# A change to a kernel

A Trainium2 kernel in raw Bass. Each change is traced through the code before it is run; then its result is given, and at the end why.

## The inputs

From the reference program:

~~~python
kernel_name = 'mk_decoder_preln_d1_seqx_r4_f8b758'
~~~

The reference program's inputs, by name, type and shape:

~~~text
x: float32 [16, 128, 256]
ctx_512: float32 [16, 128, 128]
L0_attn_w_qkv: float32 [3072, 256]
L0_attn_w_proj: float32 [256, 1024]
L0_attn_b_proj: float32 [256]
L0_xattn_Wq: float32 [256, 1024]
L0_xattn_Wk: float32 [128, 1024]
L0_xattn_Wv: float32 [128, 1024]
L0_xattn_Wo: float32 [1024, 256]
L0_xattn_bo: float32 [256]
L0_ffn_wi_w: float32 [1024, 256]
L0_ffn_wo_w: float32 [256, 1024]
L0_ffn_lora_As: float32 [8, 16, 256]
L0_ffn_lora_Bs: float32 [8, 1024, 16]
L0_ffn_top_k_indices: int32 [2]
L0_ffn_top_k_values: float32 [2]
~~~

## The kernel

This version passes the check below. Parts that the changes do not touch are left out, as marked.

~~~python
import numpy as np
import concourse.bass as bass
from concourse import mybir
from concourse.alu_op_type import AluOpType as ALU
F32 = mybir.dt.float32
F32R = mybir.dt.float32r
BF16 = mybir.dt.bfloat16
I16 = mybir.dt.int16
I32 = mybir.dt.int32
ACT = mybir.ActivationFunctionType
AX = mybir.AxisListType.X
P = 128
B, NT, D = 16, 128, 256
H, DH = 16, 64
E = H * DH
F = 1024
CTX = 128
RANK = 16
GB = 4
G = B // GB
TOK = GB * NT
KD = D // P
NP = H // 2
NF = F // P
NQ = 4
STEP = 256
QW = E // NQ
FIX = 4096.0
GROW = 1.0 + 2.0 ** -22
LOW = -(8.0 * FIX - 1.0)
EPS = 1e-5
def sbuf_map(nc):
    state = {"at": (nc.sbuf_base + 63) // 64 * 64}
    def place(name, shape, dtype, at=None):
        nbytes = int(np.prod(shape[1:])) * mybir.dt.size(dtype)
        nbytes = (nbytes + 31) // 32 * 32
        if at is None:
            at = state["at"]
            state["at"] = at + nbytes
        return nc.alloc_sbuf_tensor_at(name, list(shape), dtype, offset=at), at, at + nbytes
    return place, state
BLOCKS = 3 * NP
LAG = 3
def build(nc, x, ctxT, wqk, wv, wp, b_proj, wB, bo, wiT, wdT, lora_A, lora_AT, lora_BT, top_i, top_v, out):
    place, mem = sbuf_map(nc)
    def sb(name, shape, dtype, at=None):
        return place(name, shape, dtype, at)[0]
# ... lines 48 to 74 left out
    la0, _, nxt = place("la0", [96, D], F32R, at=nxt)
    merge = sb("merge", [P, TOK], F32, at=s_at)
    o_sgn = sb("o_sgn", [P, TOK], BF16)
    aT_sb = sb("aT_sb", [P, 8, NT], F32)
# ... lines 79 to 107 left out
    cT_raw, _, nxt = place("cT_raw", [P, TOK], F32, at=nxt)
    cT_hi, _, nxt = place("cT_hi", [P, TOK], F32R, at=nxt)
    cT_lo, _, nxt = place("cT_lo", [P, TOK], F32R, at=nxt)
    idx_sb, _, nxt = place("idx_sb", [1, 2], I32, at=nxt)
    assert nxt <= region_p
    cw_raw = sb("cw_raw", [P, 4, F], F32, at=cw_at)
    wi_hi, wi_lo, wi_raw = (w[:, 0:2, :] for w in (cw_hi, cw_lo, cw_raw))
    wd_hi, wd_lo, wd_raw = (w[:, 2:4, :].rearrange("p a (f d) -> p (a f) d", d=D) for w in (cw_hi, cw_lo, cw_raw))
    lb1T, _, nxt = place("lb1T", [96, F], F32R, at=region_p)
    lb2T, _, nxt = place("lb2T", [96, F], F32R, at=nxt)
    laT_hi, _, nxt = place("laT_hi", [P, KD, P], F32R, at=nxt)
# ... lines 119 to 122 left out
    hid0, _, nxt = place("hid0", [P, 2, TOK], F32, at=region_b)
    relu1, _, nxt = place("relu1", [P, TOK], F32, at=nxt)
    hid, _, nxt = place("hid", [P, 2, TOK], F32, at=nxt)
    lowT, _, nxt = place("lowT", [96, TOK], F32R, at=nxt)
    oT2_hi, _, nxt = place("oT2_hi", [P, TOK], F32R, at=nxt)
    oT2_lo, _, nxt = place("oT2_lo", [P, TOK], F32R, at=nxt)
    assert nxt <= region_b + 4 * 4 * E
    tile_hi, tile_lo = (oT2_hi, oT_hi), (oT2_lo, oT_lo)
    assert mem["at"] <= nc.sbuf_usable_end, mem["at"] - nc.sbuf_usable_end
    banks = [nc.alloc_psum_tensor(f"bank{i}", [P, 512], F32) for i in range(8)]
    y_ps = banks[0:2]
    proj_ps = banks[2:4]
    s_ps = banks[4:6]
    t_ps = banks[6]
    o_ps = banks[7]
    one_ps = banks[2]
    pT_ps = (banks[3], banks[6])
    low_ps = banks[2]
    up_ps = banks[4:8]
    def sem(name):
        return nc.alloc_semaphore(name)
    ld_x = [None] + [sem(f"ld_x{g}") for g in range(1, G)]
    ld_x0 = [sem(f"ld_x0_{b}") for b in range(GB)]
    ld_qk = [sem(f"ld_qk{s}") for s in range(NP)]
    ld_v = [sem(f"ld_v{q}") for q in range(NQ)]
    lh_qk = [None] + [sem(f"lh_qk{s}") for s in range(1, NP)]
    lh_v = [None] + [sem(f"lh_v{q}") for q in range(1, NQ)]
    lh_wp, lh_wB, lh_wd = (sem(n) for n in ("lh_wp", "lh_wB", "lh_wd"))
    ld_wp, ld_b, ld_bb, ld_top, out_done = (sem(n) for n in ("ld_wp", "ld_b", "ld_bb", "ld_top", "out_done"))
    ld_wB, ld_ctx, ld_idx = sem("ld_wB"), sem("ld_ctx"), sem("ld_idx")
    ld_wi, ld_wd, ld_la, ld_la0, ld_lb = (sem(n) for n in ("ld_wi", "ld_wd", "ld_la", "ld_la0", "ld_lb"))
    g_warm = sem("g_warm")
    w0_hi, w0_lo, w_lo, wB_done, g_tick = sem("w0_hi"), sem("w0_lo"), sem("w_lo"), sem("wB_done"), sem("g_tick")
    b_chi, b_clo, b_blk, b_q, b_k, b_v = (
        sem(n) for n in ("b_chi", "b_clo", "b_blk", "b_q", "b_k", "b_v"))
    b_S, b_mx, b_nm, b_e, b_rs, b_p, b_T = (sem(n) for n in ("b_S", "b_mx", "b_nm", "b_e", "b_rs", "b_p", "b_T"))
    b_pT, b_av, b_ohi, b_olo, b_pj = (sem(n) for n in ("b_pT", "b_av", "b_ohi", "b_olo", "b_pj"))
    b_z, b_xb, b_x = sem("b_z"), sem("b_xb"), sem("b_x")
    g_la, g_la0, g_lb, cw_done = sem("g_la"), sem("g_la0"), sem("g_lb"), sem("cw_done")
    m_mm, m_out, m_sum, m_hi = (sem(n) for n in ("m_mm", "m_out", "m_sum", "m_hi"))
    c_t, c_thi, c_tlo, c_u, c_u2 = (sem(n) for n in ("c_t", "c_thi", "c_tlo", "c_u", "c_u2"))
    c_g0, c_r1, c_g, c_ghi, c_glo, c_y0, c_dn, c_x = (
        sem(n) for n in ("c_g0", "c_r1", "c_g", "c_ghi", "c_glo", "c_y0", "c_dn", "c_x"))
    g_const, g_rstd, g_pow = sem("g_const"), sem("g_rstd"), sem("g_pow")
    idb = sem("idb")
    ln_bn, ln_mv, ln_xn, ln_T, ln_hi, ln_lo = (sem(n) for n in ("ln_bn", "ln_mv", "ln_xn", "ln_T", "ln_hi", "ln_lo"))
    g_veps = sem("g_veps")
    a_blk, a_sgn, a_ri, a_fx = sem("a_blk"), sem("a_sgn"), sem("a_ri"), sem("a_fx")
    a_S, a_ssgn, a_si, a_clip, a_e = (sem(n) for n in ("a_S", "a_ssgn", "a_si", "a_clip", "a_e"))
    a_rs, a_rsc, a_p, a_T, a_aT = (sem(n) for n in ("a_rs", "a_rsc", "a_p", "a_T", "a_aT"))
    a_av, a_osgn, a_oi, a_ohi, a_olo, a_pj = (sem(n) for n in ("a_av", "a_osgn", "a_oi", "a_ohi", "a_olo", "a_pj"))
    a_z, a_zn, a_zi, a_zf, a_x = (sem(n) for n in ("a_z", "a_zn", "a_zi", "a_zf", "a_x"))
    g_bias = sem("g_bias")
    def wait(eng, s, value):
        if isinstance(value, int) and value <= 0:
            return
        eng.wait_ge(s, value)
    LOW_ORDER = (("qk", 1), ("qk", 2), ("v", 1), ("qk", 3), ("qk", 4), ("v", 2), ("p", 0), ("qk", 5), ("p", 1),
                 ("qk", 6), ("v", 3), ("p", 2), ("qk", 7), ("p", 3))
    def low_count(kind, i):
        return LOW_ORDER.index((kind, i)) + 1
    def low_part(kind, i):
        if kind == "p":
            return (w[:, 2 * i:2 * i + 2, :].rearrange("p a d -> p (a d)") for w in (wp_raw, wp_hi, wp_lo))
        if kind == "v":
            return (w[:, i, :, :].rearrange("p k c -> p (k c)") for w in (wv_raw, wv_hi, wv_lo))
        return (w[:, i, :, :, :].rearrange("p k a c -> p (k a c)") for w in (wqk_raw, wqk_hi, wqk_lo))
# ... lines 190 to 193 left out
    with nc.Block() as block:
        @block.sync
        def _(sp):
            def load_x(g):
                sp.dma_start(x_sb[:, g * GB:(g + 1) * GB, :],
                             x[g * GB:(g + 1) * GB].rearrange("b p d -> p b d")).then_inc(ld_x[g], 16)
# ... lines 200 to 250 left out
        def _(pool):
            def load_high(kind, i):
                if kind == "v":
                    nc.gpsimd.dma_start(wv_hi[:, i, :, :], wv[:, i, :, :]).then_inc(lh_v[i], 16)
                elif kind == "qk":
                    nc.gpsimd.dma_start(wqk_hi[:, i, :, :, :], wqk[:, i, :, :, :]).then_inc(lh_qk[i], 16)
                elif i == 0:
                    nc.gpsimd.dma_start(wp_hi[:, :, :], wp).then_inc(lh_wp, 16)
            def minus_high(lo, raw, hi, width):
                for c in range(0, width, STEP):
                    last = nc.gpsimd.tensor_tensor(lo[:, c:c + STEP], raw[:, c:c + STEP], hi[:, c:c + STEP].bitcast(F32),
                                                   ALU.subtract)
                return last
            def make_low(kind, i):
                raw_in, hi_in = {"qk": (ld_qk, lh_qk), "v": (ld_v, lh_v), "p": ((ld_wp,) * 4, (lh_wp,) * 4)}[kind]
                pool.wait_ge(raw_in[i], 16)
                pool.wait_ge(hi_in[i], 16)
                raw, hi, lo = low_part(kind, i)
                minus_high(lo, raw, hi, 512).then_inc(w_lo, 1)
# ... lines 270 to 278 left out
            def inv_std(n, scaled=False):
# ... lines 280 to 289 left out
                i.then_inc(g_rstd, 1)
            def a_weights(n, half):
                wait(pool, a_rs, n + 1)
                wait(pool, a_p, n - 1)
                nc.gpsimd.tensor_tensor(rsc[:, half, :], rsum[:, half, :], growth[:, :], ALU.mult).then_inc(a_rsc, 1)
                wait(pool, a_T, n - 1)
                wait(pool, a_rsc, n + 1)
                nc.gpsimd.sem_inc(g_tick, 1)
                for t in range(8):
                    i = nc.gpsimd.tensor_scalar(p_int[:, half, t, :], e_sb[:, half, t, :], rsc[:, half, t:t + 1], -0.5,
                                                ALU.mult, ALU.add)
                i.then_inc(a_p, 1)
            def a_limited(g, j):
                wait(pool, a_z, 2 * (g - 1) + j + 1)
                if j == 1:
                    wait(pool, a_zi, 2 * (g - 1) + 1)
                nc.gpsimd.sem_inc(g_tick, 1)
                nc.gpsimd.tensor_scalar(near[:, :], raw_b[:, j * TOK:(j + 1) * TOK], 0.5, -0.5, ALU.min,
                                        ALU.max).then_inc(a_zn, 1)
# ... lines 309 to 320 left out
            def a_slot(g, s, first=False, last=False):
                if first and s == 4:
                    inv_std(g + 1, scaled=True)
                if not (first and s == 0):
                    a_weights(NP * g + s - 1, (s - 1) % 2)
                if not first and s == 1:
                    inv_std(g + 1, scaled=True)
                if first and s == 5:
                    pool.wait_ge(ld_b, 16)
                    nc.gpsimd.tensor_scalar(bias_a[:, :], bias_a[:, :], FIX, 0.0, ALU.mult, ALU.add).then_inc(g_bias, 1)
                    pool.wait_ge(g_bias, 1)
                if not first and s == 3:
                    a_limited(g, 0)
                if not first and s == 4:
                    a_limited(g, 1)
                if not first and s in (4, 5):
                    a_add_rows(g, s - 4)
                if last and s == 6:
                    pool.wait_ge(ld_ctx, 16)
                    nc.gpsimd.tensor_copy(cT_hi[:, :], cT_raw[:, :]).then_inc(b_chi, 1)
                    pool.wait_ge(b_chi, 1)
                    minus_high(cT_lo, cT_raw, cT_hi, TOK).then_inc(b_clo, 1)
                if not first and s in (0, 2):
                    chunk = 2 * (g - 1) + s // 2
                    raw, hi, lo = (w[:, bass.ds(chunk, 1), :].rearrange("p a e -> p (a e)") for w in (wB_raw, wB_hi, wB_lo))
                    minus_high(lo, raw, hi, E).then_inc(wB_done, 1)
# ... lines 347 to 375 left out
            a_weights(NP * G - 1, 1)
            def b_weights(n, half):
                wait(pool, b_rs, n + 1)
                wait(pool, b_T, n - 1)
                nc.gpsimd.sem_inc(g_tick, 1)
                for t in range(8):
                    i = nc.gpsimd.tensor_scalar(p_f[:, half, t, :], e_sb[:, half, t, :], rsum[:, half, t:t + 1], 0.0, ALU.mult, ALU.add)
                i.then_inc(b_p, 1)
            def b_add_bias(g, j):
                if j == 0:
                    wait(pool, ln_xn, G + g + 1)
                    if isinstance(g, int):
                        pool.wait_ge(ld_bb, 16)
                nc.gpsimd.sem_inc(g_tick, 1)
                for b in range(2):
                    xx = x_sb[:, bass.ds(g * GB + 2 * j + b, 1), :].rearrange("p a d -> p (a d)")
                    i = nc.gpsimd.tensor_tensor(xx, xx, bias_b[:, :], ALU.add)
                i.then_inc(b_xb, 1)
            def b_add_rows(g, j):
                wait(pool, b_z, 2 * (g - 1) + j + 1)
                wait(pool, b_xb, 2 * g)
                nc.gpsimd.sem_inc(g_tick, 1)
                for b in range(2):
                    xx = x_sb[:, bass.ds((g - 1) * GB + 2 * j + b, 1), :].rearrange("p a d -> p (a d)")
                    i = nc.gpsimd.tensor_tensor(xx, xx, raw_b[:, j * TOK + b * D:j * TOK + (b + 1) * D], ALU.add)
                i.then_inc(b_x, 1)
            def merge_chunk(c):
                return slice(c // 2, c // 2 + 1), slice(TOK * (c % 2), TOK * (c % 2) + TOK)
            def merged_sum(c):
                pool.wait_ge(m_out, c + 1)
                kt, cols = merge_chunk(c)
                w = cw_raw[:, kt, cols].rearrange("p a f -> p (a f)")
                for col in range(0, TOK, STEP):
                    i = nc.gpsimd.tensor_tensor(w[:, col:col + STEP], w[:, col:col + STEP], merge[:, col:col + STEP], ALU.add)
                i.then_inc(m_sum, 1)
            def merged_low(c):
                pool.wait_ge(m_hi, c + 1)
                kt, cols = merge_chunk(c)
                lo, raw, hi = (w[:, kt, cols].rearrange("p a f -> p (a f)") for w in (cw_lo, cw_raw, cw_hi))
                i = minus_high(lo, raw, hi, TOK)
                if c % 2 == 1:
                    i.then_inc(cw_done, 1)
            def b_slot(g, s, first=False, merging=False):
                if not (first and s == 0):
                    b_weights(NP * g + s - 1, (s - 1) % 2)
                if s == 4:
                    inv_std(G + g + 1)
                if first and s == 3:
                    a_limited(G, 0)
                if first and s == 5:
                    a_limited(G, 1)
                if first and s in (5, 7):
                    a_add_rows(G, (s - 5) // 2)
                if s == 2 and not first and not merging:
                    pool.wait_ge(ld_wd, 16)
                    pool.wait_ge(lh_wd, 16)
                    raw, hi, lo = (w[:, bass.ds(g, 1), :].rearrange("p a f -> p (a f)") for w in (cw_raw, cw_hi, cw_lo))
                    minus_high(lo, raw, hi, F).then_inc(cw_done, 1)
                if s in (0, 1):
                    b_add_bias(g, s)
                if not first and s in (4, 5):
                    b_add_rows(g, s - 4)
                if merging:
                    if s == 0:
                        pool.wait_ge(ld_lb, 16 * 6)
                        pool.wait_ge(g_lb, 2)
                        nc.gpsimd.tensor_copy(lb1T[:, :], lb_raw[:, :]).then_inc(g_lb, 1)
                    if s == 1:
                        pool.wait_ge(g_lb, 3)
                        pool.wait_ge(b_xb, 4)
                        for c in range(0, F, STEP):
                            i = nc.gpsimd.tensor_tensor(lb1T[64:96, c:c + STEP], lb_raw[64:96, c:c + STEP],
                                                        lb1T[64:96, c:c + STEP].bitcast(F32), ALU.subtract)
                        i.then_inc(g_lb, 1)
                        pool.wait_ge(g_lb, 4)
                    if s == 2:
                        nc.gpsimd.tensor_scalar(lb2T[:, :], lb1T[:, :].bitcast(F32), lora_sign[:, 0:1], 0.0, ALU.mult,
                                                ALU.add).then_inc(g_lb, 1)
                    if s in (3, 4, 5, 6):
                        merged_sum(s - 3)
                    if s in (4, 5, 6, 7):
                        merged_low(s - 4)
            for s in range(NP):
# ... lines 459 to 461 left out
                if s == 6:
# ... lines 463 to 471 left out
                    pool.wait_ge(ld_la0, 16 * 3)
                    nc.gpsimd.tensor_copy(la0[:, :], la0_raw[:, :]).then_inc(g_la0, 1)
                    pool.wait_ge(g_la0, 2)
                    nc.gpsimd.tensor_tensor(la0[32:64, :], la0_raw[32:64, :], la0[32:64, :].bitcast(F32),
# ... lines 476 to 501 left out
        def _(pe):
            def split3(out_, w_pair, m_pair, first, last, **kw):
                (wh, wl), (mh, ml) = w_pair, m_pair
                pe.matmul(out_, wl, mh, start=first, stop=False, **kw)
                pe.matmul(out_, wh, ml, start=False, stop=False, **kw)
                return pe.matmul(out_, wh, mh, start=False, stop=last, **kw)
            pe.wait_ge(g_warm, 1)
            def keep_busy(count):
                for _ in range(count):
                    pe.matmul(t_ps[:, :], s_sgn[:, 0, 0:P], s_sgn[:, 0, :], start=True, stop=True)
            keep_busy(26)
            pe.wait_ge(g_const, 6)
            def normed_T(n, prev_reads):
                wait(pe, ln_xn, n + 1)
                prev_reads()
                for kt in range(KD):
                    for b in range(GB):
                        last = pe.transpose(proj_ps[kt][:, b * P:(b + 1) * P], xn[:, b, kt * P:(kt + 1) * P],
                                            ident[:, :])
                    last.then_inc(ln_T, 1)
            def a_block_free(g, m):
                if m < 2:
                    wait(pe, ln_lo, 2 * g + 1 + m)
                else:
                    wait(pe, a_ri, BLOCKS * g + m - 1)
            def a_block(g, m, weights):
                a_block_free(g, m)
                for kt in range(KD):
                    if m == 0 and kt == 1:
                        wait(pe, ln_lo, 2 * g + 2)
                    last = split3(proj_ps[m % 2][:, :], [w[:, kt, :] for w in weights],
                                  [t[:, kt, :] for t in (xnT_hi, xnT_lo)], kt == 0, kt == KD - 1)
                last.then_inc(a_blk, 1)
            def a_rows(g, s):
                m = 3 * s + 2
                a_block_free(g, m)
                for i in range(2):
                    b = 2 * (s % 2) + i
                    for kt in range(KD):
                        last = split3(proj_ps[m % 2][:, i * QW:(i + 1) * QW],
                                      [t[:, kt, b * P:(b + 1) * P] for t in (xnT_hi, xnT_lo)],
                                      [w[:, s // 2, kt, :] for w in (wv_hi, wv_lo)], i == 0 and kt == 0, kt == KD - 1,
                                      skip_group_check=True)
                last.then_inc(a_blk, 1)
            def a_transpose(n, half):
                wait(pe, a_p, n + 1)
                wait(pe, a_aT, n)
                for t in range(8):
                    last = pe.transpose(t_ps[:, t * 64:(t + 1) * 64].bitcast(BF16),
                                        p_int[:, half, t, :].bitcast(BF16), ident_b[:, :])
                last.then_inc(a_T, 1)
            def a_attend(n, p, v_count):
                wait(pe, a_aT, n + 1)
                wait(pe, a_fx, v_count)
                wait(pe, a_oi, n)
                for b in range(GB):
                    for hh in range(2):
                        h0 = (2 * p + hh) * DH
                        last = pe.matmul(o_ps[hh * DH:(hh + 1) * DH, b * P:(b + 1) * P], v_sb[:, b, h0:h0 + DH],
                                         aT_sb[:, GB * hh + b, :], start=True, stop=True)
                last.then_inc(a_av, 1)
# ... lines 563 to 584 left out
            def a_slot(g, s, first=False):
                n = NP * g + s
                lagged = not (first and s < LAG)
                if lagged:
                    a_transpose(n - LAG, (s - LAG) % 2)
                if first and s > 0:
                    wait(pe, w_lo, low_count("qk", s))
                for i in range(2):
                    a_block(g, 3 * s + i, [w[:, s, :, i, :] for w in (wqk_hi, wqk_lo)])
                def project(batches=range(GB)):
                    if not (first and s <= LAG):
                        p = (s - LAG - 1) % NP
                        if first:
                            wait(pe, w_lo, low_count("p", p // 2))
                        project_out(n - LAG - 1, p, a_olo, a_pj, (wp_hi, wp_lo), (a_z, 2 * g), batches)
                project(range(GB) if s < NP - 1 else (0, 1, 2))
                if first and s == 0:
                    wait(pe, w0_lo, 2)
                elif first and s % 2 == 0:
                    wait(pe, w_lo, low_count("v", s // 2))
                a_rows(g, s)
                if s == NP - 1:
                    project((3,))
                if lagged:
                    p = (s - LAG) % NP
                    gg = g if s >= LAG else g - 1
                    a_attend(n - LAG, p, BLOCKS * gg + 6 * (p // 2) + 6)
                if s == NP - 1:
                    normed_T(g + 1, lambda: wait(pe, a_ri, BLOCKS * (g + 1)))
                a_scores(n, s, BLOCKS * g + 3 * s + 2)
# ... lines 615 to 617 left out
            pe.wait_ge(idb, 1)
            for s in range(NP):
                a_slot(0, s, first=True)
            with pe.Fori(1, G) as g:
                for s in range(NP):
                    a_slot(g, s)
            pe.wait_ge(wB_done, 6)
            def b_block(g, s, what):
                if what == "q":
                    wait(pe, ln_lo, 2 * (G + g) + 2)
                    wait(pe, b_k, NP * g + s)
                    for kt in range(KD):
                        last = split3(one_ps[:, :], [w[kt][:, s * P:(s + 1) * P] for w in (wq_hi, wq_lo)],
                                      [t[:, kt, :] for t in (xnT_hi, xnT_lo)], kt == 0, kt == KD - 1)
                elif what == "k":
                    wait(pe, b_v, NP * g + s + 1)
                    last = split3(one_ps[:, :], [w[:, s * P:(s + 1) * P] for w in (wk_hi, wk_lo)],
                                  [t[:, :] for t in (cT_hi, cT_lo)], True, True)
                else:
                    wait(pe, b_q, NP * g + s + 1)
                    if s == 0:
                        wait(pe, b_clo, g + 1)
                    col = QW * (s // 2)
                    for i in range(2):
                        b = 2 * (s % 2) + i
                        last = split3(one_ps[:, i * QW:(i + 1) * QW], [t[:, b * P:(b + 1) * P] for t in (cT_hi, cT_lo)],
                                      [w[:, col:col + QW] for w in (wvB_hi, wvB_lo)], i == 0, True,
                                      skip_group_check=True)
                last.then_inc(b_blk, 1)
            def b_transpose(n, half):
                wait(pe, b_p, n + 1)
                if isinstance(n, int) and n == 0:
                    wait(pe, a_aT, NP * G)
                wait(pe, b_pT, n)
                for hh in range(2):
                    for b in range(GB):
                        last = pe.transpose(pT_ps[hh][:, b * P:(b + 1) * P], p_f[:, half, GB * hh + b, :], ident[:, :])
                last.then_inc(b_T, 1)
            def b_attend(n, p, v_count):
                wait(pe, b_pT, n + 1)
                wait(pe, b_v, v_count)
                if isinstance(n, int) and n == 0:
                    wait(pe, a_oi, NP * G)
                wait(pe, b_olo, n)
                for b in range(GB):
                    for hh in range(2):
                        h0 = (2 * p + hh) * DH
                        last = pe.matmul(o_ps[hh * DH:(hh + 1) * DH, b * P:(b + 1) * P], v_sb[:, b, h0:h0 + DH],
                                         aT_sb[:, GB * hh + b, :], start=True, stop=True)
                last.then_inc(b_av, 1)
            def b_scores(g, n, s):
                wait(pe, b_q, n + 1)
                wait(pe, b_k, n + 1)
                if isinstance(n, int) and n == 0:
                    wait(pe, a_si, 2 * NP * G)
                wait(pe, b_e, n)
                for b in range(GB):
                    for hh in range(2):
                        last = pe.matmul(s_ps[hh][:, b * P:(b + 1) * P],
                                         q_sb[hh * DH:(hh + 1) * DH, s % 2, b * P:(b + 1) * P],
                                         k_sb[hh * DH:(hh + 1) * DH, s % 2, b * P:(b + 1) * P],
                                         start=True, stop=True)
                        if b == GB - 1:
                            last.then_inc(b_S, 1)
            def b_merge(c):
                if c == 0:
                    pe.wait_ge(g_la0, 3)
                    pe.wait_ge(g_lb, 4)
                kt, half = c // 2, c % 2
                pe.matmul(pT_ps[0][:, :], la0[:, kt * P:(kt + 1) * P], lb1T[:, half * TOK:(half + 1) * TOK],
                          start=True, stop=True).then_inc(m_mm, 1)
            def b_slot(g, s, first=False, drain=False, merging=False):
                n = NP * g + s
                lagged = not (first and s < LAG) and not (drain and s >= LAG)
                def transposes():
                    if merging and s in (4, 5, 6, 7):
                        pe.wait_ge(m_out, s - 3)
                    if first and s < LAG:
                        a_transpose(NP * G + s - LAG, (s - LAG) % 2)
                    if lagged:
                        if s == 0:
                            wait(pe, ln_lo, 2 * (G + g) + 2)
                        b_transpose(n - LAG, (s - LAG) % 2)
                def project(batches=range(GB)):
                    p = (s - LAG - 1) % NP
                    if first and s <= LAG:
                        project_out(NP * G + s - LAG - 1, p, a_olo, a_pj, (wp_hi, wp_lo), None, batches)
                    else:
                        project_out(n - LAG - 1, p, b_olo, b_pj, (wo_hi, wo_lo),
                                    (a_z, 2 * G) if first else (b_z, 2 * g), batches)
                def attend():
                    if first and s < LAG:
                        p = NP + s - LAG
                        a_attend(NP * G + s - LAG, p, BLOCKS * (G - 1) + 6 * (p // 2) + 6)
                    if lagged:
                        p = (s - LAG) % NP
                        gg = g if s >= LAG else g - 1
                        b_attend(n - LAG, p, NP * gg + 2 * (p // 2) + 2)
                if drain:
# ... lines 717 to 719 left out
                    elif s < LAG:
                        c_up(0, s - 1)
                    project()
                    attend()
                    return
                if s == 0:
                    project((0, 1))
                    transposes()
                    b_block(g, s, "q")
                    b_block(g, s, "v")
                    project((2, 3))
                    if first:
                        attend()
                    b_block(g, s, "k")
                else:
                    b_block(g, s, "q")
                    transposes()
                    b_block(g, s, "v")
                    project()
                    if merging and s in (3, 4, 5, 6):
                        wait(pe, b_pT, n - LAG + 1)
                        b_merge(s - 3)
                    b_block(g, s, "k")
                if not (first and s == 0):
                    attend()
                if s == NP - 1:
                    def free():
                        wait(pe, b_k, n + 1)
                        wait(pe, b_pT, n - LAG + 1)
                    normed_T(G + g + 1, free)
                b_scores(g, n, s)
            for s in range(NP):
                b_slot(0, s, first=True)
            for s in range(NP):
                b_slot(1, s, merging=True)
            with pe.Fori(2, G) as g:
                for s in range(NP):
                    b_slot(g, s)
            def c_low(g, first):
                wait(pe, ln_lo, 2 * (2 * G + g) + 2)
                if first:
                    pe.wait_ge(cw_done, 5)
                    pe.wait_ge(b_k, NP * G)
                for kt in range(KD):
                    last = split3(low_ps[:, :], [w[:, kt, :] for w in (laT_hi, laT_lo)],
                                  [t[:, kt, :] for t in (xnT_hi, xnT_lo)], kt == 0, kt == KD - 1)
                last.then_inc(c_t, 1)
            def c_up(g, s):
                if isinstance(g, int) and g == 0:
                    pe.wait_ge(*(((b_e, NP * G),) * 2 + ((b_pT, NP * G), (b_olo, NP * G)))[s % 4])
                wait(pe, c_r1, NF * g + s - 3)
                for kt in range(KD):
                    last = split3(up_ps[s % 4][:, :], [w[:, kt, s * P:(s + 1) * P] for w in (wi_hi, wi_lo)],
                                  [t[:, kt, :] for t in (xnT_hi, xnT_lo)], kt == 0, kt == KD - 1)
                last.then_inc(c_u, 1)
            def c_low_rank(g, p, n):
                wait(pe, c_g0, n + 1)
                if p == 0:
                    wait(pe, c_tlo, g + 1)
                pe.matmul(up_ps[p % 4][:, :], lb2T[:, p * P:(p + 1) * P], lowT[:, :], start=False, stop=True,
                          skip_group_check=True).then_inc(c_u2, 1)
            for s in range(LAG):
                b_slot(G, s, drain=True)
            def c_slot(g, s, first=False, last=False, drain=False):
                n = NF * g + s
                if not drain and s > (2 if first else 0):
                    c_up(g, s)
                if s == NF - 1 and not last:
# ... lines 788 to 790 left out
                if not (first and s < 3):
# ... lines 792 to 797 left out
                    for b in range(GB):
                        last = split3(y_ps[b // 2][:, (b % 2) * D:(b % 2 + 1) * D],
                                      [t[p % 2][:, b * P:(b + 1) * P] for t in (tile_hi, tile_lo)],
                                      [w[:, p, :] for w in (wd_hi, wd_lo)], p == 0 and b % 2 == 0, p == NF - 1,
# ... lines 802 to 823 left out
        def _(act):
# ... lines 825 to 827 left out
            for kind, raw_in in (("qk", ld_qk[0]), ("v", ld_v[0])):
                act.wait_ge(raw_in, 16)
                raw, hi, _ = low_part(kind, 0)
                nc.scalar.copy(hi, raw).then_inc(w0_hi, 1)
            def xnT_high(n):
                for kt in range(KD):
                    wait(act, ln_T, 2 * n + kt + 1)
                    nc.scalar.copy(xnT_hi[:, kt, :], proj_ps[kt][:, :]).then_inc(ln_hi, 1)
            def sign_of(g, m):
                wait(act, a_blk, BLOCKS * g + m + 1)
                wait(act, a_ri, BLOCKS * g + m - 1)
                nc.scalar.activation(sgn[:, m % 2, :], proj_ps[m % 2][:, :], ACT.Sign).then_inc(a_sgn, 1)
            def a_weightsT(n):
                wait(act, a_T, n + 1)
                wait(act, a_av, n)
                nc.scalar.activation(aT_sb[:, :, :].rearrange("p a t -> p (a t)"), t_ps[:, :].bitcast(I16),
                                     ACT.Copy, scale=GROW / FIX).then_inc(a_aT, 1)
            def a_exp(n, half, i):
                if i == 0:
                    wait(act, a_p, n - 1)
                    wait(act, a_rs, n)
                wait(act, a_clip, 2 * n + 1 + i)
                for j in range(4):
                    t = 4 * i + j
                    last = nc.scalar.activation(e_sb[:, half, t, :], si[:, i, j * P:(j + 1) * P], ACT.Exp,
                                                scale=1.0 / FIX, accum_out=sums[:, t:t + 1])
                last.then_inc(a_e, 1)
            def a_out_sign(n):
                wait(act, a_av, n + 1)
                wait(act, a_oi, n)
                nc.scalar.activation(o_sgn[:, :], o_ps[:, :], ACT.Sign).then_inc(a_osgn, 1)
            def a_out_high(n):
                wait(act, a_oi, n + 1)
                wait(act, a_pj, n)
                nc.scalar.copy(oT_hi[:, :], oi[:, :]).then_inc(a_ohi, 1)
            def a_slot(g, s, first=False):
                n = NP * g + s
                lagged = not (first and s < LAG)
                if lagged:
                    a_weightsT(n - LAG)
                sign_of(g, 3 * s)
                sign_of(g, 3 * s + 1)
                if not (first and s == 0):
                    a_exp(n - 1, (s - 1) % 2, 0)
                sign_of(g, 3 * s + 2)
                if lagged:
                    a_out_sign(n - LAG)
                if s == NP - 1:
                    xnT_high(g + 1)
                if not (first and s == 0):
                    a_exp(n - 1, (s - 1) % 2, 1)
                if lagged:
                    a_out_high(n - LAG)
                for i in range(2):
                    wait(act, a_S, 2 * n + i + 1)
                    wait(act, a_si, 2 * n + i - 1)
                    nc.scalar.activation(s_sgn[:, i, :], s_ps[i][:, :], ACT.Sign).then_inc(a_ssgn, 1)
# ... lines 885 to 890 left out
            def b_y_out(g):
                wait(act, b_pj, NP * g)
                if isinstance(g, int) and g == G:
                    wait(act, b_x, 2 * g - 2)
                else:
                    wait(act, b_xb, 2 * g + 1)
                for j in range(2):
                    nc.scalar.copy(raw_b[:, j * TOK:(j + 1) * TOK], y_ps[j][:, :]).then_inc(b_z, 1)
            def merged_high(c):
                act.wait_ge(m_sum, c + 1)
                kt, half = c // 2, c % 2
                nc.scalar.copy(cw_hi[:, kt, half * TOK:(half + 1) * TOK],
                               cw_raw[:, kt, half * TOK:(half + 1) * TOK]).then_inc(m_hi, 1)
            def b_slot(g, s, first=False, drain=False, merging=False):
                n = NP * g + s
                lagged = not (first and s < LAG) and not (drain and s >= LAG)
                if not drain:
                    if s == 0 and not first:
                        wait(act, ld_ctx, 16 * (g + 1))
                        wait(act, b_blk, BLOCKS * g)
                        nc.scalar.copy(cT_hi[:, :], cT_raw[:, :]).then_inc(b_chi, 1)
                    if first and s == 0:
                        a_weightsT(NP * G - LAG)
                    wait(act, b_S, 2 * n - 2)
                    wait(act, b_blk, BLOCKS * g + 3 * s + 1)
                    if first and s < 2:
                        wait(act, a_S, 2 * (NP * G + s) - 2)
                    nc.scalar.copy(q_sb[:, s % 2, :], one_ps[:, :]).then_inc(b_q, 1)
                if first and 0 < s < LAG:
                    a_weightsT(NP * G + s - LAG)
                if first and s == 0:
                    a_exp(NP * G - 1, 1, 0)
                    a_exp(NP * G - 1, 1, 1)
                if (not (first and s == 0)) and not (drain and s >= 1):
                    if first and s in (1, 2):
                        wait(act, a_p, NP * G - 2 + s)
                    wait(act, b_p, n - 2)
                    wait(act, b_rs, n - 1)
                    for hh in range(2):
                        wait(act, b_nm, 2 * n - 1 + hh)
                        for t in range(GB * hh, GB * hh + GB):
                            last = nc.scalar.activation(e_sb[:, (s - 1) % 2, t, :], s_ps[hh][:, (t % 4) * P:(t % 4 + 1) * P], ACT.Exp,
                                                        bias=neg_max[:, t:t + 1], scale=DH ** -0.5,
                                                        accum_out=sums[:, t:t + 1])
                    last.then_inc(b_e, 1)
                if s == LAG and not first:
                    b_y_out(g)
                if merging and s in (3, 4, 5, 6):
                    act.wait_ge(m_mm, s - 2)
                    wait(act, m_sum, s - 3)
                    nc.scalar.copy(merge[:, :], pT_ps[0][:, :]).then_inc(m_out, 1)
                if s == NP - 1 and not drain:
                    xnT_high(G + g + 1)
                if first and s < LAG:
                    a_out_sign(NP * G + s - LAG)
                    a_out_high(NP * G + s - LAG)
                if lagged:
                    wait(act, b_av, n - LAG + 1)
                    if first and s == LAG:
                        wait(act, a_pj, NP * G)
                    wait(act, b_pj, n - LAG)
                    nc.scalar.copy(oT_hi[:, :], o_ps[:, :]).then_inc(b_ohi, 1)
                if merging and s in (4, 5, 6, 7):
                    merged_high(s - 4)
            for s in range(NP):
                b_slot(0, s, first=True)
# ... lines 957 to 961 left out
            def c_low_high(g):
                wait(act, c_t, g + 1)
                nc.scalar.copy(lowT[:, :], low_ps[0:96, :]).then_inc(c_thi, 1)
            for s in range(LAG):
                b_slot(G, s, drain=True)
                if s == 0:
                    c_low_high(0)
            def c_slot(g, s, first=False, last=False, drain=False):
# ... lines 970 to 979 left out
                if not (first and s < 1) and not (drain and s >= 1):
# ... lines 981 to 983 left out
                    wait(act, c_dn, n - 2)
                    nc.scalar.copy(tile_hi[p % 2][:, :], hid[:, p % 2, :]).then_inc(c_ghi, 1)
                if first and s == 1:
                    b_y_out(G)
# ... lines 988 to 996 left out
        def _(dve):
            V = nc.vector
            def norm_stats(n, g, batches=range(GB)):
                for b in batches:
                    i = V.bn_stats(bn_st[:, b, :], x_sb[:, bass.ds(g * GB + b, 1), :].rearrange("p a d -> p (a d)"))
                if GB - 1 in batches:
                    i.then_inc(ln_bn, 1)
            def add_rows(gp, j, z, done):
                xx = x_sb[:, bass.ds(gp * GB + 2 * j, 2), :].rearrange("p a d -> p (a d)")
                V.tensor_tensor(xx, xx, z, ALU.add).then_inc(done, 1)
            def norm_moments():
                for b in range(GB):
                    i = V.bn_aggr(mv[:, b, :], bn_st[:, b, :])
                i.then_inc(ln_mv, 1)
            def norm_apply(n, g, T_count, batches=range(GB)):
                wait(dve, T_count[0], T_count[1])
                wait(dve, g_rstd, n + 1)
                for b in batches:
                    i = V.tensor_scalar(xn[:, b, :], x_sb[:, bass.ds(g * GB + b, 1), :].rearrange("p a d -> p (a d)"),
                                        mv[:, b, 0:1], rstd[:, b:b + 1], ALU.subtract, ALU.mult)
                if GB - 1 in batches:
                    i.then_inc(ln_xn, 1)
# ... lines 1019 to 1029 left out
            def xnT_low(n):
                for kt in range(KD):
                    wait(dve, ln_hi, 2 * n + kt + 1)
                    V.tensor_tensor(xnT_lo[:, kt, :], proj_ps[kt][:, :], xnT_hi[:, kt, :].bitcast(F32),
                                    ALU.subtract).then_inc(ln_lo, 1)
            def to_int(g, m):
                wait(dve, a_sgn, BLOCKS * g + m + 1)
                wait(dve, a_fx, BLOCKS * g + m - 1)
                V.scalar_tensor_tensor(ri[:, m % 2, :], sgn[:, m % 2, :], -0.5, proj_ps[m % 2][:, :],
                                       ALU.mult, ALU.add).then_inc(a_ri, 1)
            def clipped(g, m, dst, src, scale):
                wait(dve, a_ri, BLOCKS * g + m + 1)
                V.tensor_scalar(dst, src, LOW, scale, ALU.max, ALU.mult).then_inc(a_fx, 1)
            def qk(g, s, n):
                wait(dve, a_S, 2 * n - 2)
                m = 3 * s
                to_int(g, m)
                to_int(g, m + 1)
                clipped(g, m, q_sb[:, s % 2, :], ri[:, m % 2, :], GROW / (FIX * DH ** 0.5))
                clipped(g, m + 1, k_sb[:, s % 2, :], ri[:, (m + 1) % 2, :], 1.0)
            def v_free(g, s):
                return NP * (g - 1) + 2 * (s // 2) + 2
            def v_rows(s):
                return v_sb[:, 2 * (s % 2):2 * (s % 2) + 2, QW * (s // 2):QW * (s // 2) + QW]
            def a_out(n):
                wait(dve, a_osgn, n + 1)
                wait(dve, a_olo, n)
                V.scalar_tensor_tensor(oi[:, :], o_sgn[:, :], -0.5, o_ps[:, :], ALU.mult, ALU.add).then_inc(a_oi, 1)
            def a_out_low(n):
                wait(dve, a_pj, n)
                wait(dve, a_ohi, n + 1)
                V.tensor_tensor(oT_lo[:, :], oi[:, :], oT_hi[:, :].bitcast(F32), ALU.subtract).then_inc(a_olo, 1)
            def a_recip(n, half):
                wait(dve, a_e, 2 * n + 2)
                wait(dve, a_rsc, n - 1)
                V.reciprocal(rsum[:, half, :], sums[:, :]).then_inc(a_rs, 1)
            def y_out(g):
                wait(dve, a_pj, NP * g)
                wait(dve, a_x, 2 * g)
                bias = bias_a[:, :].rearrange("p (a d) -> p a d", a=1).broadcast_to([P, 2, D])
                for j in range(2):
                    V.tensor_tensor(raw_b[:, j * TOK:(j + 1) * TOK].rearrange("p (a d) -> p a d", a=2),
                                    y_ps[j][:, :].rearrange("p (a d) -> p a d", a=2), bias, ALU.add).then_inc(a_z, 1)
            def round_y(g, j):
                count = 2 * (g - 1) + j + 1
                wait(dve, a_zn, count)
                V.scalar_tensor_tensor(zi[:, j, :], raw_b[:, j * TOK:(j + 1) * TOK], GROW, near[:, :], ALU.mult,
                                       ALU.subtract).then_inc(a_zi, 1)
            def between_groups(g, s, first):
                stats_at, apply_at = (2, 5) if first else (0, 2)
                if s in (stats_at, stats_at + 1):
                    norm_stats(g + 1, (g + 1) % G, (0, 1) if s == stats_at else (2, 3))
                if s in (apply_at, 6):
                    norm_apply(g + 1, (g + 1) % G, (ln_T, 2 * g + 2), (0, 1) if s == apply_at else (2, 3))
                if not first and s == LAG:
                    y_out(g)
                if not first and s in (4, 5):
                    round_y(g, s - 4)
            def a_slot(g, s, first=False):
                n = NP * g + s
                lagged = not (first and s < LAG)
                qk(g, s, n)
                if first and s == 2:
                    dve.wait_ge(ld_x[1], 16)
                if first and s == NP - 1:
                    dve.wait_ge(g_bias, 1)
                    for loaded in ld_x[2:]:
                        dve.wait_ge(loaded, 16)
                between_groups(g, s, first)
                stats_done = s == (3 if first else 1)
                if stats_done:
                    wait(dve, ln_bn, g + 2)
                to_int(g, 3 * s + 2)
                if stats_done:
                    norm_moments()
                if not first:
                    wait(dve, a_av, v_free(g, s))
                if lagged:
                    a_out(n - LAG)
                clipped(g, 3 * s + 2, v_rows(s), ri[:, s % 2, :].rearrange("p (a c) -> p a c", a=2), 1.0)
                if s == NP - 1:
                    xnT_low(g + 1)
                if not (first and s == 0):
                    a_recip(n - 1, (s - 1) % 2)
                if lagged:
                    a_out_low(n - LAG)
                for i in range(2):
                    wait(dve, a_ssgn, 2 * n + i + 1)
                    V.scalar_tensor_tensor(si[:, i, :], s_sgn[:, i, :], -0.5, s_ps[i][:, :], ALU.mult,
                                           ALU.add).then_inc(a_si, 1)
                for i in range(2):
                    wait(dve, a_si, 2 * n + i + 1)
                    V.tensor_scalar(si[:, i, :], si[:, i, :], LOW, None, ALU.max).then_inc(a_clip, 1)
            dve.wait_ge(w0_hi, 2)
            raw, hi, lo = low_part("v", 0)
            V.tensor_tensor(lo, raw, hi.bitcast(F32), ALU.subtract).then_inc(w0_lo, 1)
            xnT_low(0)
            for s in range(NP):
                a_slot(0, s, first=True)
            with dve.Fori(1, G) as g:
                for s in range(NP):
                    a_slot(g, s)
            def b_v_rows(g, s):
                wait(dve, b_blk, BLOCKS * g + 3 * s + 2)
                V.tensor_copy(v_rows(s), one_ps[:, :].rearrange("p (a c) -> p a c", a=2)).then_inc(b_v, 1)
            def b_k_rows(g, s):
                n = NP * g + s
                if isinstance(n, int) and n < 2:
                    wait(dve, a_S, 2 * (NP * G + s) - 2)
                wait(dve, b_S, 2 * n - 2)
                wait(dve, b_blk, BLOCKS * g + 3 * s + 3)
                V.tensor_copy(k_sb[:, s % 2, :], one_ps[:, :]).then_inc(b_k, 1)
            def b_slot(g, s, first=False, drain=False):
                n = NP * g + s
                lagged = not (first and s < LAG) and not (drain and s >= LAG)
                if not drain:
                    if s == 0 and not first:
                        wait(dve, b_chi, g + 1)
                        V.tensor_tensor(cT_lo[:, :], cT_raw[:, :], cT_hi[:, :].bitcast(F32), ALU.subtract).then_inc(b_clo, 1)
                if not drain and s in (5, 6):
                    norm_apply(G + g + 1, (g + 1) % G, (ln_T, 2 * (G + g) + 2), (0, 1) if s == 5 else (2, 3))
                if (not (first and s == 0)) and not (drain and s >= 1):
                    for hh in range(2):
                        wait(dve, b_S, 2 * n - 1 + hh)
                        half = slice(GB * hh, GB * hh + GB)
                        V.reduce_max(mx[:, half], s_ps[hh][:, :].rearrange("p (a t) -> p a t", a=GB), AX).then_inc(b_mx, 1)
                    for hh in range(2):
                        half = slice(GB * hh, GB * hh + GB)
                        wait(dve, b_mx, 2 * n - 1 + hh)
                        V.tensor_scalar(neg_max[:, half], mx[:, half], -DH ** -0.5, None, ALU.mult).then_inc(b_nm, 1)
                if first and 1 <= s <= LAG:
                    a_out_low(NP * G + s - 1 - LAG)
                if lagged:
                    wait(dve, b_T, n - LAG + 1)
                    if first and s == LAG:
                        wait(dve, a_av, NP * G)
                    wait(dve, b_av, n - LAG)
                    for hh in range(2):
                        i = V.tensor_copy(aT_sb[:, GB * hh:GB * hh + GB, :].rearrange("p a t -> p (a t)"),
                                          pT_ps[hh][:, :])
                    i.then_inc(b_pT, 1)
                if not drain:
                    if first:
                        wait(dve, a_av, v_free(G, s))
                    else:
                        wait(dve, b_av, v_free(g, s))
                    if s == 4:
                        wait(dve, ln_bn, G + g + 2)
                    b_v_rows(g, s)
                    if s == 1 and not first:
                        dve.wait_ge(a_x, 2 * G + 2)
                    if s in (1, 2 if first else 3):
                        norm_stats(G + g + 1, (g + 1) % G, (0, 1) if s == 1 else (2, 3))
                    if s == 4:
                        norm_moments()
                    if first and s == LAG:
# ... lines 1186 to 1214 left out
            def c_expert0(g, s, n):
                wait(dve, c_u, n + 1)
                wait(dve, c_g, n - 1)
                V.tensor_scalar(hid0[:, s % 2, :], up_ps[s % 4][:, :], 0.0, top_sb[:, 0:1], ALU.max,
                                ALU.mult).then_inc(c_g0, 1)
            def c_low_low(g):
                wait(dve, c_thi, g + 1)
                V.tensor_tensor(lowT[32:64, :], low_ps[32:64, :], lowT[32:64, :].bitcast(F32),
                                ALU.subtract).then_inc(c_tlo, 1)
# ... lines 1224 to 1273 left out
INPUTS = ["x", "ctx_512", "L0_attn_w_qkv", "L0_attn_w_proj", "L0_attn_b_proj", "L0_xattn_Wq", "L0_xattn_Wk",
          "L0_xattn_Wv", "L0_xattn_Wo", "L0_xattn_bo", "L0_ffn_wi_w", "L0_ffn_wo_w", "L0_ffn_lora_As",
          "L0_ffn_lora_Bs", "L0_ffn_top_k_indices", "L0_ffn_top_k_values"]
def kernel(**inputs):
# ... lines 1278 to 1302 left out
    for name, a in laid_out.items():
        a = np.ascontiguousarray(a)
        arrays[f"in_{name}"] = a
        args.append(nc.dram_tensor(f"in_{name}", a.shape, mybir.dt.from_np(a.dtype), kind="ExternalInput").ap())
    out = nc.dram_tensor("out", (B, NT, D), F32, kind="ExternalOutput").ap()
# ... lines 1308 to 1311 left out
~~~

## The check

Each version is built for the chip and then run in the instruction-level simulator with its race detector on. The run must end, and the outputs must be finite and agree with the reference within bounds. A version can fail by a data race, a semaphore race, a deadlock, NaN or inf, wrong values, a read of memory that it has not written, or a refusal by the build. The simulator fills memory that was never written with NaN and refuses most reads of bytes that still belong to an earlier tile.

## Change 1, to the kernel above

~~~diff
--- before.py
+++ after.py
@@ -135,7 +135,7 @@
     s_ps = banks[4:6]
     t_ps = banks[6]
     o_ps = banks[7]
-    one_ps = banks[2]
+    one_ps, v_ps = banks[2], banks[3]
     pT_ps = (banks[3], banks[6])
     low_ps = banks[2]
     up_ps = banks[4:8]
@@ -155,6 +155,7 @@
     w0_hi, w0_lo, w_lo, wB_done, g_tick = sem("w0_hi"), sem("w0_lo"), sem("w_lo"), sem("wB_done"), sem("g_tick")
     b_chi, b_clo, b_blk, b_q, b_k, b_v = (
         sem(n) for n in ("b_chi", "b_clo", "b_blk", "b_q", "b_k", "b_v"))
+    b_pT0 = sem("b_pT0")
     b_S, b_mx, b_nm, b_e, b_rs, b_p, b_T = (sem(n) for n in ("b_S", "b_mx", "b_nm", "b_e", "b_rs", "b_p", "b_T"))
     b_pT, b_av, b_ohi, b_olo, b_pj = (sem(n) for n in ("b_pT", "b_av", "b_ohi", "b_olo", "b_pj"))
     b_z, b_xb, b_x = sem("b_z"), sem("b_xb"), sem("b_x")
@@ -630,17 +631,18 @@
                         last = split3(one_ps[:, :], [w[kt][:, s * P:(s + 1) * P] for w in (wq_hi, wq_lo)],
                                       [t[:, kt, :] for t in (xnT_hi, xnT_lo)], kt == 0, kt == KD - 1)
                 elif what == "k":
-                    wait(pe, b_v, NP * g + s + 1)
+                    wait(pe, b_q, NP * g + s + 1)
                     last = split3(one_ps[:, :], [w[:, s * P:(s + 1) * P] for w in (wk_hi, wk_lo)],
                                   [t[:, :] for t in (cT_hi, cT_lo)], True, True)
                 else:
-                    wait(pe, b_q, NP * g + s + 1)
+                    wait(pe, b_v, NP * g + s)
+                    wait(pe, b_pT0, NP * g + s - LAG + 1)
                     if s == 0:
                         wait(pe, b_clo, g + 1)
                     col = QW * (s // 2)
                     for i in range(2):
                         b = 2 * (s % 2) + i
-                        last = split3(one_ps[:, i * QW:(i + 1) * QW], [t[:, b * P:(b + 1) * P] for t in (cT_hi, cT_lo)],
+                        last = split3(v_ps[:, i * QW:(i + 1) * QW], [t[:, b * P:(b + 1) * P] for t in (cT_hi, cT_lo)],
                                       [w[:, col:col + QW] for w in (wvB_hi, wvB_lo)], i == 0, True,
                                       skip_group_check=True)
                 last.then_inc(b_blk, 1)
@@ -649,6 +651,7 @@
                 if isinstance(n, int) and n == 0:
                     wait(pe, a_aT, NP * G)
                 wait(pe, b_pT, n)
+                wait(pe, b_v, min(n + LAG, NP * G) if isinstance(n, int) else n + LAG)
                 for hh in range(2):
                     for b in range(GB):
                         last = pe.transpose(pT_ps[hh][:, b * P:(b + 1) * P], p_f[:, half, GB * hh + b, :], ident[:, :])
@@ -684,7 +687,7 @@
                     pe.wait_ge(g_la0, 3)
                     pe.wait_ge(g_lb, 4)
                 kt, half = c // 2, c % 2
-                pe.matmul(pT_ps[0][:, :], la0[:, kt * P:(kt + 1) * P], lb1T[:, half * TOK:(half + 1) * TOK],
+                pe.matmul(pT_ps[1][:, :], la0[:, kt * P:(kt + 1) * P], lb1T[:, half * TOK:(half + 1) * TOK],
                           start=True, stop=True).then_inc(m_mm, 1)
             def b_slot(g, s, first=False, drain=False, merging=False):
                 n = NP * g + s
@@ -732,8 +735,8 @@
                         attend()
                     b_block(g, s, "k")
                 else:
+                    transposes()
                     b_block(g, s, "q")
-                    transposes()
                     b_block(g, s, "v")
                     project()
                     if merging and s in (3, 4, 5, 6):
@@ -745,7 +748,7 @@
                 if s == NP - 1:
                     def free():
                         wait(pe, b_k, n + 1)
-                        wait(pe, b_pT, n - LAG + 1)
+                        wait(pe, b_v, n + 1)
                     normed_T(G + g + 1, free)
                 b_scores(g, n, s)
             for s in range(NP):
@@ -938,7 +941,7 @@
                 if merging and s in (3, 4, 5, 6):
                     act.wait_ge(m_mm, s - 2)
                     wait(act, m_sum, s - 3)
-                    nc.scalar.copy(merge[:, :], pT_ps[0][:, :]).then_inc(m_out, 1)
+                    nc.scalar.copy(merge[:, :], pT_ps[1][:, :]).then_inc(m_out, 1)
                 if s == NP - 1 and not drain:
                     xnT_high(G + g + 1)
                 if first and s < LAG:
@@ -1131,7 +1134,7 @@
                     a_slot(g, s)
             def b_v_rows(g, s):
                 wait(dve, b_blk, BLOCKS * g + 3 * s + 2)
-                V.tensor_copy(v_rows(s), one_ps[:, :].rearrange("p (a c) -> p a c", a=2)).then_inc(b_v, 1)
+                V.tensor_copy(v_rows(s), v_ps[:, :].rearrange("p (a c) -> p a c", a=2)).then_inc(b_v, 1)
             def b_k_rows(g, s):
                 n = NP * g + s
                 if isinstance(n, int) and n < 2:
@@ -1165,9 +1168,8 @@
                         wait(dve, a_av, NP * G)
                     wait(dve, b_av, n - LAG)
                     for hh in range(2):
-                        i = V.tensor_copy(aT_sb[:, GB * hh:GB * hh + GB, :].rearrange("p a t -> p (a t)"),
-                                          pT_ps[hh][:, :])
-                    i.then_inc(b_pT, 1)
+                        V.tensor_copy(aT_sb[:, GB * hh:GB * hh + GB, :].rearrange("p a t -> p (a t)"),
+                                      pT_ps[hh][:, :]).then_inc((b_pT0, b_pT)[hh], 1)
                 if not drain:
                     if first:
                         wait(dve, a_av, v_free(G, s))
~~~

### Trace

1. Hunks in order.
- Map: `one_ps, v_ps = banks[2], banks[3]`. Bank 3 is also `pT_ps[0]` and `proj_ps[1]`.
- New semaphore `b_pT0`.
- `b_block`: "k" waits `b_q` instead of `b_v`. "v" waits `b_v` at NP*g+s and `b_pT0` at NP*g+s-LAG+1, and writes `v_ps`.
- `b_transpose`: added wait on `b_v`, n+LAG, capped at 32 when n is an int.
- `b_merge` and the ACT copy into `merge`: bank 3 becomes bank 6.
- PE `b_slot`, s>0: transposes go ahead of the "q" block.
- `free()`: `b_pT` replaced by `b_v` at n+1.
- `b_v_rows` reads `v_ps`.
- DVE copies of `pT_ps`: one increment each, `b_pT0` then `b_pT`.

2. Bank 3, first trips. Does anything still live there when v(0) is written? The last earlier user is `normed_T(G)` through `proj_ps[1]`. In slot 0 the "q" block comes ahead of the "v" block on PE and waits `ln_lo` 2G+2, which is the count after `xnT_low` has read both banks; `xnT_high` precedes it through `ln_hi`. So v(0) finds bank 3 drained. v(1) waits `b_v`>=1 and v(2) waits `b_v`>=2. Their `b_pT0` thresholds are -1 and 0, which `wait` drops, and no B transpose exists yet. The A transposes of slots 0 to 2 use bank 6 only.

3. Bank 3, slot 3: PE runs `b_transpose(0)`, which waits `b_v` min(3,32)=3, so v(2) is copied out. It writes banks 3 and 6 and increments `b_T`. DVE waits `b_T` 1, copies bank 3 (`b_pT0`=1), then bank 6 (`b_pT`=1). v(3) waits `b_v` 3 and `b_pT0` 3-3+1=1. It may run beside the bank 6 copy, which is a different bank. Middle trip, g=2, s=4, n=20: transposes(17) wait `b_v` 20, v(20) waits `b_pT0` 18, and the DVE copy of v waits `b_blk` 24*2+12+2=62. Writers and readers of bank 3 alternate, each behind a count.

4. Group boundary, n=8g+7. `free()` waits `b_k` n+1 and `b_v` n+1. Was the dropped `b_pT` wait needed? Bank 3's last content before `normed_T` is now v(n), itself behind `b_pT0` n-LAG+1, so `b_v` covers it. Bank 6 is not touched by `normed_T`. Next slot 0: `transposes()` keeps `wait(pe, ln_lo, 2 * (G + g) + 2)` before overwriting bank 3, and the "q" block waits the same count for bank 2.

5. Bank 2. q(n) waits `b_k` n, ACT copies it and raises `b_q` to n+1, k(n) waits `b_q` n+1, and DVE copies it at `b_blk` 3n+3. Did k need `b_v`? That wait protected v data in the shared bank; the v data is now in bank 3. k also reads `cT_hi` and `cT_lo`: v waited `b_clo` g+1 earlier on the same PE stream. `b_blk` is still incremented by PE in the order q, v, k. The PSUM page of the Trainium skill says matmuls complete in program order, so 3n+1, 3n+2 and 3n+3 name q, v and k, even when k now finishes before v is copied.

6. Accumulation bits. The v group uses start only for i==0. Its output covers 128 partitions, so the bank's bits clear in all four quadrants (PSUM page again); the i==1 columns then overwrite on their first matmul and accumulate afterwards. Transposed values in bank 3 cannot leak in, and both halves stay within one 2 KiB bank.

7. Merge, g=1, s=3..6. `b_merge(c)` is preceded by `wait(pe, b_pT, n - LAG + 1)`. That count comes from the second DVE copy, the one reading bank 6, so the target is free. ACT reads `pT_ps[1]` after `m_mm` s-2, which matches the new target. The following transposes, slots 4 to 7, wait `m_out` s-3 (1 to 4) before writing bank 6. No DVE read of bank 6 can start until the next `b_T`, which lies after `m_out`. No bank collision.

8. Does moving transposes before q create a cycle? Slot 1: `a_transpose(30)` waits `a_aT` 30, given by ACT in slot 0 before its q copy. Slot 2: `a_aT` 31 comes from ACT after the slot 1 q copy, whose matmul is already issued. Its `a_p` 32 needs `a_rs` 32; the DVE call that supplies it is in left-out lines of `b_slot`, so its place is not seen. The `a_exp` calls it needs are in ACT slot 0. Slot 3: `a_aT` 32 comes from ACT slot 2. For n>=3, transposes need `b_p` n-2, given by Pool in slot n-2 at its head, plus `b_v` n from DVE slot n-1. None needs q(n).

9. Does v waiting `b_pT0` close a cycle? DVE slot n first needs `b_S` 2n (scores of n-1, issued earlier), `b_T` n-2 (just issued) and `b_av` n-3 (attend in slot n-1). In first slot 3 it also runs `a_out_low(31)`: `a_pj` 31 comes from the projection in PE slot 2, `a_ohi` 32 from ACT slot 2, and `a_av` 32 from PE slot 2. All precede v(3). At s=5 and 6 `norm_apply` waits `g_rstd`, from Pool at s=4 after DVE moments of slot 4. At s=0, `b_chi` needs `b_blk` 24g, already complete. The merge wait `m_out` 1 in slot 4 is fed by ACT slot 3, whose `b_y_out(1)` needs `b_pj` 8 from the projection ahead of the merge. No cycle in the printed lines.

10. `b_attend` still waits `b_pT` n+1. Does that cover the first copy, now with its own increment? The first copy precedes the second on DVE's strict FIFO queue, as it did when one increment covered both. A WAR on `aT_sb` is held by the DVE wait on `b_av` n-LAG before both copies.

11. Drain, s=0..2: transposes(29..31) would need `b_v` 32, 33, 34; the cap gives 32, which 32 v blocks reach. s=0 keeps the `ln_lo` wait. The drain lines of PE `b_slot` are partly left out. `c_low` in bank 2 waits `b_k` 32, and `c_up` to bank 6 waits `b_pT` 32. In `Fori(2, G)` n is not an int and the uncapped value is at most 31, reachable. One more semaphore makes roughly 130 visible.

12. Weighing: no fault found. The riskiest new access is v in bank 3 against the hh=0 transpose copy, closed by `wait(pe, b_pT0, NP * g + s - LAG + 1)` one way and by the `b_v` wait in `b_transpose` the other. What remains open is the left-out placement of the A reciprocal and of the drain calls. The forecast is that the version passes.

Verdict before the run: it passes the check (chance of passing: 88 in 100).

### Result

The version passed the check. It also gave the right result on a Trainium2 chip.

## Why change 1 passed

A near version deadlocked:

~~~text
DeadlockException: Deadlock detected!
simulate(): machine quiescent with 40 timeline(s) still parked — deadlock:
  core 0 I-1422: parked on SemWait { wait: SyncWait { sync_type: semaphore, id: 170, ant_name: Some("b_z"), wait_mode: sem_ge_imm, wait_value: Some(8), wait_reg: None }, receive_overhead_ns: 8 }
  core 0 I-209: parked on SemWait { wait: SyncWait { sync_type: semaphore, id: 193, ant_name: Some("c_x"), wait_mode: sem_ge_imm, wait_value: Some(1), wait_reg: None }, receive_overhead_ns: 0 }
  core 0 I-4392: parked on SemWait { wait: SyncWait { sync_type: semaphore, id: 156, ant_name: Some("b_v"), wait_mode: sem_ge_imm, wait_value: Some(33), wait_reg: None }, receive_overhead_ns: 29 }
~~~

From that version to this one:

~~~diff
--- before.py
+++ after.py
@@ -652,5 +652,5 @@
                     wait(pe, a_aT, NP * G)
                 wait(pe, b_pT, n)
-                wait(pe, b_v, n + LAG)
+                wait(pe, b_v, min(n + LAG, NP * G) if isinstance(n, int) else n + LAG)
                 for hh in range(2):
                     for b in range(GB):
~~~

The easiest place to break was the guard for bank 3, now shared by `v_ps` and `pT_ps[0]`. One direction is held by `wait(pe, b_pT0, NP * g + s - LAG + 1)`, the other by the `b_v` wait in `b_transpose`. That second wait runs on past the last group: the drain calls `b_transpose(n - LAG, ...)` with n - LAG = 29, 30, 31, so `n + LAG` asks for 32, 33, 34. `b_v` is raised once per v block, 8 × 4 = 32 times, and the DVE `b_slot` skips `b_v_rows` when draining.

The near version differs only in lacking the cap, and its message shows I-4392 parked on `b_v` with value 33, which is the second drain transpose. The waits on `b_z` 8 and `c_x` 1 are likely downstream: the last `b_y_out(G)` is what lifts `b_z` from 6 to 8, and it comes after the drain. `min(n + LAG, NP * G)` holds the three thresholds at 32, enough to show that the last v copy has left bank 3. In `Fori(2, G)` n is not an int, and the uncapped value ends at 31.

The rule is that a wait must not exceed the increments its semaphore ever gets; it comes from the code's counts and the message.

The trace in hindsight. The forecast was right. Step 11 decided it: it recomputed 32, 33, 34 for the drain and closed them with the cap, exactly where the near version parks. Steps 3, 4 and 7 close the bank 3 and bank 6 hazards with the lines that do so. Steps 8 and 9 rested partly on left-out lines (the A reciprocal in the DVE `b_slot`), and step 11 on the partly unseen drain of the PE `b_slot`; the completed run settles both doubts.

To carry over. When a change adds a semaphore wait inside a helper that lagged drain calls also use, compute its threshold for the last drain calls and compare it with the total number of increments, not only with the steady-state trips.
